# A change to a kernel

A Trainium2 kernel in raw Bass. Each change is traced through the code before it is run; then its result is given, and at the end why.

## The kernel

This version passes the check below. Parts that the changes do not touch are left out, as marked.

~~~python
from contextlib import ExitStack
import concourse.bass as bass
from concourse import mybir
ALU = mybir.AluOpType
ACT = mybir.ActivationFunctionType
AX = mybir.AxisListType
F32 = mybir.dt.float32
F32R = mybir.dt.float32r
BF16 = mybir.dt.bfloat16
U32 = mybir.dt.uint32
I32 = mybir.dt.int32
P = 128
EPS = 1e-5
STATE_FLOOR = -1e38
Z_CAP = 60.0
class Chain:
    def __init__(self, engine, sem, per_round):
        self.engine, self.sem, self.per_round = engine, sem, per_round
    def begin(self, r, n=0):
        self.base, self.n = r * self.per_round, n
    def link(self, ins, alone=None):
        self.n += 1
        ins.then_inc(self.sem, 1)
        self.engine.wait_ge(self.sem, self.base + self.n)
        if alone:
            alone(self.engine)
    def end(self):
        assert self.n == self.per_round, (self.n, self.per_round)
def build_tower(nc, a, out):
    NB, T2, C = a["x"].shape
    T = T2 // 2
    F = a["L0_ffn_upT"].shape[1]
    E = a["L1_ffn_routerT"].shape[1]
    HEADS, HD = 12, C // 12
    KC, CL = 2, C - P
    G = 4
    NG = NB // G
    N = G * T
    SEG, M = G + G // 2, N + N // 2
    SIDES = ((slice(0, G), slice(0, N)), (slice(G, SEG), slice(N, M)))
    FM = F // P
    HJ, HC = 4, HEADS // 4
    ET = 512
    ES = ET // P
    REGION = NB * T + ET
    NF, EH = NB * T * 2 // ET, ET // 2
    NT = NF + E - 1
    MAXT = NB * T // ET
    EARLY = 4
    NFU, NU = NF - EARLY, NT - EARLY
    HB, LB = 2, 4
    CH = 128
    INFO = 8
    ROW = INFO + C + CL
    assert T == P and N == 512 and 2 * CL == P and NT > 2 * LB and EARLY == LB
    seen = N * (NG - 1)
    assert 2 * seen >= E * 3 * ET and seen >= (E - 1) * ET
    rows_in = nc.dram_tensor("expert_rows_in", (E * REGION + ET, ROW), F32).ap()
    total = out.rearrange("b p c -> (b p) c")
    b1_columns = nc.dram_tensor("b1_columns", (E * P, FM), F32).ap()
    with ExitStack() as ctx:
        def sb(name, shape, dt=F32):
            return ctx.enter_context(nc.sbuf_tensor(name, shape, dt))
        ps = ctx.enter_context(nc.psum_tensor("ps", [P, 8, 512], F32))
# ... lines 65 to 71 left out
        def sg(name, shape, dt=F32):
            return towers.enter_context(nc.sbuf_tensor(name, shape, dt))
# ... lines 74 to 99 left out
        def flat(n):
            return buf[n][:, :]
        def steps(n):
            return buf[n][:, :].rearrange("p (s t) -> p s t", t=T)
# ... lines 104 to 128 left out
        before = sg("before", [P, P], BF16)
# ... lines 130 to 188 left out
        most = sg("most", [P, 2])
        most_off = sg("most_off", [1, EARLY])
        taken = sg("taken", [P, 2, E])
        n_seen = sg("n_seen", [P, E])
# ... lines 193 to 227 left out
        def ring(depth, name, shape, dt=F32):
            return [sb(f"{name}{b}", shape, dt) for b in range(depth)]
# ... lines 230 to 235 left out
        x_lo = ring(HB, "x_lo", [P, ET], F32R)
        eb1 = ring(LB, "eb1", [P, FM])
        eb2 = ring(LB, "eb2", [P, C])
        etoken = ring(LB, "etoken", [P, ES], U32)
        eweight = ring(LB, "eweight", [P, ES])
        first_is = ring(LB, "first_is", [P, ES])
        ex = ring(LB, "ex", [P, ES, ROW])
        h_full = sb("h_full", [P, FM, ET])
        h_hi, h_lo = [], []
# ... lines 245 to 266 left out
        S = {n: ctx.enter_context(nc.semaphore(n)) for n in names}
        e_w1 = [ctx.enter_context(nc.semaphore(f"e_w1_{b}")) for b in range(HB)]
        e_w2 = [ctx.enter_context(nc.semaphore(f"e_w2_{b}")) for b in range(HB)]
        e_bias = [ctx.enter_context(nc.semaphore(f"e_bias{b}")) for b in range(LB)]
        N_LOADS, SP_LOADS = 42, 33
        RESULT_LINKS = 2
        W1_LOADS, BIAS_LOADS = 3, 2
        e_rows_in = [ctx.enter_context(nc.semaphore(f"e_rows_in{b}")) for b in range(LB)]
        block = ctx.enter_context(nc.Block())
        def stand_alone(engine):
            engine.sem_inc(S["passed"], 1)
        def filling(g):
            return isinstance(g, int) and g < 3
        def fill_round(i):
            return isinstance(i, int) and 0 <= i < 3
        def after_fill(i):
            return isinstance(i, int) and i == 3
        def wkv_banks(g):
            if not filling(g):
                return dict(r=0, k=0, v=0)
            return dict(r=4, k=0, v=6) if g < 2 else dict(r=6, k=0, v=0)
        def queries_bank(t):
            return ps[:, 7 if t == 0 else 3, 0:HC * P]
        def stages(i):
            if isinstance(i, int):
                return [i - n if 0 <= i - n < NG else None for n in range(-1, 5)]
            return [i - n for n in range(-1, 5)]
        def rounds(engine, round_):
            for i in range(-1, 5):
                round_(i)
            with engine.Fori(5, NG - 1) as i:
                round_(i)
            for i in range(NG - 1, NG + 4):
                round_(i)
        def expert_steps(engine, step, first):
            for j in range(first, LB):
                step((j // LB, j % LB))
            whole = (NF - 2) // LB
            with engine.Fori(1, whole) as i:
                for u in range(LB):
                    step((i, u))
            for j in range(whole * LB, NT + 1):
                step((j // LB, j % LB))
        def shift(t, d):
            i, u = t
            i, u = i + (u + d) // LB, (u + d) % LB
            if isinstance(i, int) and not 0 <= LB * i + u < NT:
                return None
            return (i, u)
        def number(t):
            return LB * t[0] + t[1]
        def uses(t):
            kept = 1 if t[1] % HB == 0 and at_least(t, HB) else 0
            return (LB // HB) * t[0] + t[1] // HB + 1 - kept
        def splits(t, d=0):
            n = number(t) + d
            return n if not isinstance(t[0], int) or n >= HB else n + 1
        def at_least(t, n):
            return not isinstance(t[0], int) or number(t) >= n
        def last_round(i):
            return isinstance(i, int) and i == NG + 2
        def early(j):
            return (j // LB, j % LB)
        def rows_bank(t):
            return 2 if at_least(t, 1) else 0
        def subtiles(t):
            return ES if not isinstance(t[0], int) or number(t) < NF else ES // 2
        def rows_of(t):
            return subtiles(t) * P
        def added(t, d):
            j = number(t) + d + 1
            if not isinstance(t[0], int):
                return 16 * ES * j
            return 16 * (ES * min(j, NF) + ES // 2 * max(j - NF, 0))
        def chunked(w, ap):
            return [(w[:, 0], ap[0:P]), (w[:, 1], ap[CL:C])]
        def paired(w, ap):
            return [(w[:, 0], ap[0:P]), (w[0:CL, 1], ap[P:C]), (w[CL:P, 1], ap[P:C])]
        def compact(bank):
            return ps[:, bank:bank + 2, :].rearrange("p b n -> p (b n)")[:, 2 * N - M:2 * N]
        def row(ap):
            return ap.rearrange("(o n) -> o n", o=1)
        @block.sync
        def _(sp):
            x_view = a["x"].rearrange("b (t two) c -> t b (two c)", two=2)
            sp.dma_start(xt[:, :, :], x_view[:, 0:G, :]).then_inc(S["x_loaded"], 16)
            for dst, src in chunked(w_tok, a["L0_tok_w"]):
                sp.dma_start(dst, src).then_inc(S["tok_in"], 16)
            loads = [
                *paired(w_r, a["L0_attn_WrT"]),
                *paired(w_k, a["L0_attn_WkT"]),
                *paired(w_v, a["L0_attn_WvT"]),
                *paired(w_o, a["L0_attn_WoT"]),
            ]
            for dst, src in loads:
                sp.dma_start(dst, src).then_inc(S["weights_in"], 16)
            half = C // 2
            loads += [
                (chan[0:half, :, 0], a["L0_chan"][:, :, 0]),
                (chan[half:P, :, 0], a["L0_chan"][0:P - half, :, 1]),
                (chan[0:CL, :, 1], a["L0_chan"][P - half:half, :, 1]),
                (chan[CL:P, :, 1], a["L0_chan"][P - half:half, :, 1]),
            ]
            for dst, src in loads[-4:]:
                sp.dma_start(dst, src, allow_slow_non_contiguous=True).then_inc(S["weights_in"], 16)
            later = [
                *chunked(w_qkv[:, :, 0, 0:C], a["L1_attn_WqT"]),
                *chunked(w_qkv[:, :, 1, 0:C], a["L1_attn_WkT"]),
                *chunked(w_qkv[:, :, :, C:C + C // 2],
                         a["L1_attn_WvT"].rearrange("p (two c) -> p two c", two=2)),
            ]
            bv = row(a["L1_attn_bv"]).to_broadcast([P, C])
            later += [(b_raw[:, 0:C // 2], bv[:, 0:C // 2]),
                      (b_raw[:, C // 2:C // 2 + C], row(a["L1_attn_bk"]).to_broadcast([P, C])),
                      (b_raw[:, C // 2 + C:2 * C], bv[:, C // 2:C])]
            for dst, src in later:
                sp.dma_start(dst, src).then_inc(S["weights_in"], 16)
            gaps = []
            for n, name in enumerate(("L1_attn_gq", "L1_attn_gk")):
                heads_in = a[name].rearrange("(c j d) -> j d c", j=HJ, d=HD)
                gaps += [(gam[32 * j:32 * j + HD, n, :], heads_in[j]) for j in range(HJ)]
            sp.wait_ge(S["gaps_zeroed"], 1)
            for dst, src in gaps:
                sp.dma_start(dst, src, allow_slow_non_contiguous=True).then_inc(S["weights_in"], 16)
            sp.dma_start(b1_rows, a["L1_ffn_b1"].rearrange("e (m p) -> (e m) p", p=P)).then_inc(S["b1_in"], 16)
            assert len(loads) + len(later) + len(gaps) == SP_LOADS, (len(loads), len(later), len(gaps))
            def load_x(g):
                sp.wait_ge(S["a_stats"], g)
                sp.dma_start(xt[:, :, :], x_view[:, bass.ds(g * G, G), :]).then_inc(S["x_loaded"], 16)
            total_view = total.rearrange("(b p) c -> p b c", p=T)
            def store_h(g):
                sp.wait_ge(S["hF_ready"], G * (g + 1))
                sp.dma_start(total_view[:, bass.ds(g * G, G), :], resC[:, :, :]).then_inc(S["h_stored"], 16)
            def keep_h(g):
                sp.wait_ge(S["a_stats"], g + 1)
                if not isinstance(g, int) or g > 0:
                    sp.wait_ge(S["hB_ready"], g)
                sp.dma_start(hA_kept[:, :, :], hA[:, :, :]).then_inc(S["h_kept"], 16)
            load_x(1)
            keep_h(0)
            load_x(2)
            keep_h(1)
            load_x(3)
            keep_h(2)
            with sp.Fori(3, NG - 1) as i:
                load_x(i + 1)
                keep_h(i)
                store_h(i - 3)
            keep_h(NG - 1)
            store_h(NG - 4)
            store_h(NG - 3)
            store_h(NG - 2)
            sp.wait_ge(S["pad_tile_ready"], 1)
            sp.dma_start(rows_in[E * REGION:E * REGION + ET, :].rearrange("(p s) c -> p s c", s=ES),
                         pad_tile).then_inc(S["pads_stored"], 16)
            def load_rows(t):
                j, u = number(t), t[1]
                if at_least(t, LB):
                    sp.wait_ge(S["e_picked"], j - LB + 1)
                    sp.wait_ge(S["e_xT_psum"], j - LB + 1)
                at = sp.value_load(tile_row[0:1, bass.ds(j, 1)], min_val=0, max_val=E * REGION)
                sp.dma_start(ex[u][:, 0:subtiles(t), :],
                             rows_in[bass.ds(at, rows_of(t)), :].rearrange("(p s) c -> p s c", s=subtiles(t)))\
                    .then_inc(e_rows_in[u], 16)
            def expert(t):
                return sp.value_load(tile_exp[0:1, bass.ds(number(t), 1)], min_val=0, max_val=E - 1)
            def biases_of(t, e):
                u = t[1]
                if at_least(t, LB):
                    sp.wait_ge(S["e_y"], number(t) - LB + 1)
                sp.dma_start(eb1[u][:, :], b1_columns[bass.ds(e * P, P), :]).then_inc(e_bias[u], 16)
                sp.dma_start(eb2[u][:, :], a["L1_ffn_b2"][bass.ds(e, 1), :].to_broadcast([P, C]))\
                    .then_inc(e_bias[u], 16)
            def load_biases(t):
                biases_of(t, expert(t))
            def load_weights(t):
                j, b = number(t), t[1] % HB
                e = expert(t)
                w1 = a["L1_ffn_w1"]
                if at_least(t, HB):
                    sp.wait_ge(S["w_low"], splits(t, -HB))
                sp.dma_start(w1_raw[b][:, 0, :], w1[bass.ds(e * C, CH), :]).then_inc(e_w1[b], 16)
                for half in range(2):
                    sp.dma_start(w1_raw[b][half * CL:(half + 1) * CL, 1, :],
                                 w1[bass.ds(e * C + CH, CL), :]).then_inc(e_w1[b], 16)
                biases_of(t, e)
                if at_least(t, HB):
                    sp.wait_ge(S["w2_split"], splits(t, -HB))
                sp.dma_start(w2_raw[b][:, :, :],
                             a["L1_ffn_w2"][bass.ds(e * F, F), :].rearrange("(m p) n -> p m n", p=P))\
                    .then_inc(e_w2[b], 16)
            def e_step(t):
                if shift(t, 0):
                    load_rows(t)
                    load_weights(t)
            sp.wait_ge(S["first_ready"], 1)
            sp.wait_ge(S["b1_stored"], 16)
            load_weights(early(0))
            sp.wait_ge(S["scattered"], 16 * 2 * G * (NG - 1))
            load_rows(early(0))
            load_rows(early(1))
            load_weights(early(1))
            load_rows(early(2))
            load_rows(early(3))
            load_biases(early(2))
            store_h(NG - 1)
            load_weights(early(3))
            sp.wait_ge(S["pads_ready"], 1)
            for e in range(E):
                at = sp.value_load(pad_row[0:1, e:e + 1], min_val=e * REGION, max_val=(e + 1) * REGION - ET)
                sp.dma_start(rows_in[bass.ds(at, ET), :].rearrange("(p s) c -> p s c", s=ES),
                             pad_tile).then_inc(S["pads_stored"], 16)
            sp.wait_ge(S["pads_stored"], 16 * (E + 1))
            sp.wait_ge(S["scattered"], 16 * 2 * G * NG)
            sp.wait_ge(S["table_ready"], 1)
            expert_steps(sp, e_step, EARLY)
            sp.wait_ge(S["e_added"], added((0, NT - 1), 0))
        @block.tensor
        def _(pe):
            def transposes(src, bank):
                for t in range(G):
                    for k in range(KC):
                        last = nc.tensor.transpose(ps[:, bank + k, t * T:(t + 1) * T],
                                                   src[:, t, k * CL:k * CL + P], ident[:, :])
                return last
            def rest(n):
                return slice(CL * (1 - n), CL * (1 - n) + CL)
            def tokens_out(bank, xT, w):
                tiles = [(n, t) for t in range(2) for n in range(2)]
                def o(n, t):
                    return ps[:, bank + n, t * C:(t + 1) * C]
                def x(n, t, k):
                    at = k * N + (2 * n + t) * T
                    return xT[:, at:at + T]
                for n, t in tiles:
                    nc.tensor.matmul(o(n, t), x(n, t, n), w[:, n, :], start=(t == 0), stop=False)
                for n, t in tiles:
                    last = nc.tensor.matmul(o(n, t), x(n, t, 1 - n)[rest(n)], w[rest(n), 1 - n, :],
                                            start=False, stop=(t == 1))
                return last
            def transposes_paired(src, bank):
                out = compact(bank)
                for s in range(SEG):
                    last = nc.tensor.transpose(out[:, s * T:(s + 1) * T], src[:, s * T:(s + 1) * T], ident[:, :])
                return last
            def side(n):
                return slice(CL * n, CL * n + CL)
            def channels_out(bank, w, w_diag, rhs):
                out, half = compact(bank), N // 2
                for n in range(2):
                    nc.tensor.matmul(out[:, n * half:(n + 1) * half], w[:, 0, 0:P], rhs[:, n * half:(n + 1) * half],
                                     start=True, stop=False)
                for n in range(2):
                    nc.tensor.matmul(out[side(n), N:M], w[:, 0, P:C], rhs[:, n * half:(n + 1) * half],
                                     start=False, stop=False)
                for n in range(2):
                    nc.tensor.matmul(out[:, n * half:(n + 1) * half], w[side(n), 1, 0:P], rhs[side(n), N:M],
                                     start=False, stop=(n == 0))
                return nc.tensor.matmul(out[:, N:M], w_diag[:, :], rhs[:, N:M], start=False, stop=True)
            def tokens_paired(bank, xT, w):
                tiles = [(n, t) for t in range(2) for n in range(2)]
                def o(n, t):
                    return ps[:, bank + n, t * C:(t + 1) * C]
                for n, t in tiles:
                    at = (2 * n + t) * T
                    nc.tensor.matmul(o(n, t), xT[:, at:at + T], w[:, 0, :], start=(t == 0), stop=False)
                for n, t in tiles:
                    at = N + t * T
                    last = nc.tensor.matmul(o(n, t), xT[side(n), at:at + T], w[side(n), 1, :],
                                            start=False, stop=(t == 1))
                return last
            def a_delta(g):
                pe.wait_ge(S["x_diffed"], g + 1)
                if isinstance(g, int) and g == 0:
                    pe.wait_ge(S["ident_ready"], 1)
                if isinstance(g, int) and 0 < g < 3:
                    pe.wait_ge(S["k_ready"], g)
                elif not isinstance(g, int) or g > 0:
                    pe.wait_ge(S["v_ready"], g)
                transposes(xt, 0).then_inc(S["dT_psum"], 1)
            def a_scores(g):
                pe.wait_ge(S["dT_ready"], g + 1)
                if isinstance(g, int) and g == 0:
                    pe.wait_ge(S["tok_in"], 16 * KC)
                tokens_out(0, dT, w_tok).then_inc(S["tok_psum"], 1)
            def expert_biases():
                pe.wait_ge(S["b1_in"], 16)
                nc.tensor.transpose(ps[0:P, 7, 0:E * FM], b1_rows,
                                    ident[0:E * FM, 0:E * FM]).then_inc(S["b1_psum"], 1)
            def a_hidden(g):
                if isinstance(g, int) and g == 0:
                    expert_biases()
                pe.wait_ge(S["a_hn"], g + 1)
                if not isinstance(g, int) or g > 0:
                    pe.wait_ge(S["hB_ready"], g)
                transposes_paired(hnA, 0).then_inc(S["a_hT_psum"], 1)
            def a_r(g):
                pe.wait_ge(S["xr_ready"], g + 1)
                channels_out(wkv_banks(g)["r"], w_r, w_r_diag, xr).then_inc(S["r_psum"], 1)
            def a_k(g):
                if isinstance(g, int) and g == 0:
                    pe.wait_ge(S["weights_in"], 16 * N_LOADS)
                    pe.wait_ge(S["pool_consts"], 1)
                    pe.wait_ge(S["dve_consts"], 1)
                    pe.wait_ge(S["b1_ready"], 1)
                pe.wait_ge(S["xk_ready"], g + 1)
                if not filling(g):
                    pe.wait_ge(S["tanh_r_ready"], g + 1)
                channels_out(wkv_banks(g)["k"], w_k, w_k_diag, xk).then_inc(S["k_psum"], 1)
            def a_v(g):
                pe.wait_ge(S["xv_ready"], g + 1)
                pe.wait_ge(S["k_ready"], g + 1)
                channels_out(wkv_banks(g)["v"], w_v, w_v_diag, xv).then_inc(S["v_psum"], 1)
            def a_project(g, ga):
                pe.wait_ge(S["sy_ready"], g + 1)
                if ga is not None:
                    pe.wait_ge(S["tanh_ready"], ga + 1)
                tokens_paired(0, sy, w_o).then_inc(S["oproj_psum"], 1)
            def b_transposes(g):
                pe.wait_ge(S["b_hn"], g + 1)
                if not isinstance(g, int) or g > 1:
                    pe.wait_ge(S["hF_ready"], G * (g - 1))
                transposes(hnB, 2).then_inc(S["b_hT_psum"], 1)
            def c_transposes(g):
                pe.wait_ge(S["c_hn"], g + 1)
                if not isinstance(g, int) or g > 0:
                    pe.wait_ge(S["exp_ready"], 2 * G * g - 1)
                transposes(hnC, 4).then_inc(S["c_hT_psum"], 1)
            def r_transposes(g, gc):
                pe.wait_ge(S["r_hn"], g + 1)
                if gc is not None:
                    pe.wait_ge(S["qkv_out"], G * gc + G)
                transposes(hnR, 4).then_inc(S["r_hT_psum"], 1)
            def b_mlp_up(g, m):
                if isinstance(g, int) and g == 0 and m == 0:
                    pe.wait_ge(S["up_split"], 1)
                pe.wait_ge(S["b_low"], g + 1)
                if m >= 2:
                    pe.wait_ge(S["hid_ready"], FM * g + m - 1)
                terms = ((up_hi, hTB), (up_hi, hTB_lo), (up_lo, hTB))
                for n, (w, x) in enumerate(terms):
                    nc.tensor.matmul(ps[:, 2 + m % 2, :], w[:, m % 2, m * P:(m + 1) * P], x[:, m % 2, :],
                                     start=(n == 0), stop=False)
                if m % 2:
                    for n, (w, x) in enumerate(terms):
                        for k in range(2):
                            q = m - 1 + k
                            last = nc.tensor.matmul(ps[:, 2 + k, :], w[rest(k), 1 - k, q * P:(q + 1) * P],
                                                    x[rest(k), 1 - k, :], start=False, stop=(n == 2))
                    last.then_inc(S["up_psum"], 2)
            def b_mlp_down(g, ts):
                pe.wait_ge(S["hid_ready"], FM * g + FM)
                for t in ts:
                    for m in range(FM):
                        last = nc.tensor.matmul(ps[:, 2 + t // 2, (t % 2) * C:(t % 2 + 1) * C],
                                                hid[:, m, t * T:(t + 1) * T], w_down[:, m, :],
                                                start=(m == 0), stop=(m == FM - 1))
                if t == G - 1:
                    last.then_inc(S["down_psum"], 1)
# ... lines 626 to 628 left out
                def o(t, n):
                    return ps[:, 4 + 2 * (t % 2) + n, 0:half]
# ... lines 631 to 647 left out
            def heads_transposed(bank, src, t):
                for c in range(HC):
                    last = nc.tensor.transpose(ps[:, bank, c * P:(c + 1) * P],
                                               src[:, t, HJ * c:HJ * c + HJ, :].rearrange("p h d -> p (h d)"),
                                               ident[:, :])
                return last
            def counts(groups):
                pe.wait_ge(S["base_ready"], groups)
                nc.tensor.matmul(ps[:, 7, 0:E], ones_bf[:, :], run_bf[:, :],
                                 start=True, stop=True).then_inc(S["counts_psum"], 1)
            def c_keys(g, gr):
                if gr is not None:
                    pe.wait_ge(S["slots_ready"], gr + 1)
                pe.wait_ge(S["k_norm"], g + 1)
                if isinstance(gr, int) and gr == NG - 2:
                    counts(gr + 1)
                    pe.wait_ge(S["seen"], 1)
                for t in range(G):
                    heads_transposed(4 + t, kpad, t).then_inc(S["kT_psum"], 1)
            def c_queries(g, t, gb=None):
                if t == 0:
                    pe.wait_ge(S["q_norm"], g + 1)
                    pe.wait_ge(S["kT_ready"], G * g + G)
                else:
                    pe.wait_ge(S["qT_ready"], G * g + t)
                    if gb is not None:
                        pe.wait_ge(S["hC_ready"], gb + 1)
                heads_transposed(7 if t == 0 else 3, qpad, t).then_inc(S["qT_psum"], 1)
# ... lines 676 to 703 left out
            def c_project(g, t):
                pe.wait_ge(S["oT_ready"], G * g + t + 1)
                if t == 0:
                    pe.wait_ge(S["qT_ready"], G * g + G)
                else:
                    pe.wait_ge(S["hF_ready"], G * g + t)
                for c, rows in enumerate((P, C - P + 1)):
                    last = nc.tensor.matmul(ps[:, 3, 0:C], oT[0:rows, t % 2, c, :], w_ao[0:rows, c, :],
                                            start=(c == 0), stop=(c == 1))
                last.then_inc(S["aproj_psum"], 1)
            def r_logits(g):
                pe.wait_ge(S["r_hT"], g + 1)
                for k, rows in enumerate((slice(0, P), rest(0))):
                    for t in range(G):
                        last = nc.tensor.matmul(ps[:, 6, t * E:(t + 1) * E], hTC[rows, k, t * T:(t + 1) * T],
                                                w_router[rows, k, :], start=(k == 0 and t == 0),
                                                stop=(k == KC - 1 and t == G - 1))
                last.then_inc(S["logits_psum"], 1)
# ... lines 722 to 725 left out
                def all_of(ap, n):
                    return ap.rearrange("p (o e) -> p o e", o=1).to_broadcast([P, n, E])
# ... lines 728 to 734 left out
            def e_transposes(t):
                j, u = number(t), t[1]
                pe.wait_ge(e_rows_in[u], (t[0] + 1) * 16)
                if at_least(t, 1):
                    pe.wait_ge(S["x_low"], j)
                    pe.wait_ge(S["e_hid"], FM * (j - 1) + 4)
                for s in range(subtiles(t)):
                    for k in range(2):
                        last = nc.tensor.transpose(ps[:, rows_bank(t) + k, s * P:(s + 1) * P],
                                                   ex[u][:, s, INFO + k * CH:INFO + (k + 1) * CH], ident[:, :])
                last.then_inc(S["e_xT_psum"], 1)
            def e_up(t):
                j, b, n_rows = number(t), t[1] % HB, rows_of(t)
                pe.wait_ge(S["x_low"], j + 1)
                pe.wait_ge(S["w_high"], splits(t))
                pe.wait_ge(S["w_low"], splits(t))
                if at_least(t, 1):
                    pe.wait_ge(S["e_hid"], FM * j)
                for m in range(FM):
                    if m >= 4:
                        pe.wait_ge(S["e_hid"], FM * j + m - 3)
                    if m == 3 and not at_least(t, 1):
                        pe.wait_ge(S["hF_ready"], G * NG)
                    f = slice(m * P, (m + 1) * P)
# ... lines 759 to 764 left out
            def e_down(t):
                j, b = number(t), t[1] % HB
                pe.wait_ge(S["e_hid"], FM * j + FM)
                pe.wait_ge(S["e_hid_low"], FM * j + FM)
                pe.wait_ge(S["w2_split"], splits(t))
                if at_least(t, 1):
                    pe.wait_ge(S["d_exp"], RESULT_LINKS * j)
                else:
# ... lines 773 to 873 left out
            def e_step(t):
                if shift(t, 1):
                    e_up(shift(t, 1))
                if shift(t, 2):
                    e_transposes(shift(t, 2))
                if shift(t, 0):
                    e_down(t)
            expert_steps(pe, e_step, 1)
        @block.scalar
        def _(act):
            def two(bank, rows, cols):
                return ps[0:rows, bank:bank + 2, 0:cols]
            def normalise(dst, src, scale, bias, ts):
                for n, t in enumerate(ts):
                    last = nc.scalar.activation(dst(n), src(n), ACT.Identity, bias=bias[:, t:t + 1],
                                                scale=scale[:, t:t + 1])
                return last
            def ln_out(g, name, dst, src, scale, bias):
                act.wait_ge(S[f"{name}_rstd"], g + 1)
                normalise(lambda t: dst[:, t, :], lambda t: src[:, t, :], scale, bias,
                          range(G)).then_inc(S[f"{name}_hn"], 1)
            def a_out(g):
                act.wait_ge(S["a_rstd"], g + 1)
                normalise(lambda t: hnA[:, t * T:(t + 1) * T], lambda t: hA[:, t, 0:P], rstdA, shiftA, range(G))
                normalise(lambda t: hnA[:, N + t % 2 * T + t // 2 * CL:N + t % 2 * T + (t // 2 + 1) * CL],
                          lambda t: hA[:, t, P:C], rstdA, shiftA, range(G)).then_inc(S["a_hn"], 1)
            def r_out(g):
                if not isinstance(g, int) or g > 0:
                    act.wait_ge(S["scattered"], 16 * 2 * G * g)
                ln_out(g, "r", hnR, resC, rstdR, shiftR)
            def c_residual(g):
                act.wait_ge(S["c_rstd"], g + 1)
                if not isinstance(g, int) or g > 0:
                    act.wait_ge(S["r_hn"], g)
                    act.wait_ge(S["h_stored"], 16 * g)
                normalise(lambda t: resC[:, t, :], lambda t: hC[:, t, :], twiceC, shiftC,
                          range(G)).then_inc(S["res_ready"], 1)
            def heads(ap):
                return ap.rearrange("p (h d) -> p h d", d=HD)
            def c_k_norm(g):
                act.wait_ge(S["qk_rstd"], g + 1)
                normalise(lambda t: kpad[:, t, :, 0:HD], lambda t: heads(qk[:, t, 1, :]), rstd_qk, shift_qk,
                          range(1, 2 * G, 2)).then_inc(S["k_norm"], 1)
            def c_q_norm(g):
                act.wait_ge(S["qk_rstd"], g + 1)
                normalise(lambda t: qpad[:, t, :, 0:HD], lambda t: heads(qk[:, t, 0, :]), rstd_qk, shift_qk,
                          range(0, 2 * G, 2)).then_inc(S["q_norm"], 1)
            def a_delta(g):
                act.wait_ge(S["dT_psum"], g + 1)
                nc.scalar.activation(dT.rearrange("p (k n) -> p k n", k=KC), two(0, P, N),
                                     ACT.Copy).then_inc(S["dT_ready"], 1)
            def a_scores(g):
                act.wait_ge(S["tok_psum"], g + 1)
                nc.scalar.activation(tanh_d.rearrange("p (h t) c -> p h (t c)", h=2), two(0, P, 2 * C),
                                     ACT.Tanh, scale=0.5).then_inc(S["tanh_ready"], 1)
            def expert_biases():
                act.wait_ge(S["b1_psum"], 1)
                nc.scalar.activation(b1_cols, ps[0:P, 7, 0:E * FM], ACT.Copy).then_inc(S["b1_ready"], 1)
                act.wait_ge(S["b1_ready"], 1)
                act.dma_start(b1_columns.rearrange("(e p) m -> p e m", p=P),
                              b1_cols.rearrange("p (e m) -> p e m", m=FM)).then_inc(S["b1_stored"], 16)
            def a_hidden(g):
                act.wait_ge(S["a_hT_psum"], g + 1)
                nc.scalar.activation(hTA[:, :, 1:T + 1], compact(0).rearrange("p (s t) -> p s t", t=T),
                                     ACT.Copy).then_inc(S["a_hT"], 1)
            def a_gate(g):
                act.wait_ge(S["r_psum"], g + 1)
                nc.scalar.activation(tanh_r[:, :], compact(wkv_banks(g)["r"]), ACT.Tanh, scale=0.5).then_inc(S["tanh_r_ready"], 1)
            def a_kv(g, name, dst):
                if isinstance(g, int) and g == 0 and name == "k":
                    expert_biases()
                    act.wait_ge(S["weights_in"], 16 * N_LOADS)
                    act.wait_ge(S["dve_consts"], 1)
                act.wait_ge(S[f"{name}_psum"], g + 1)
                nc.scalar.activation(dst[:, :], compact(wkv_banks(g)[name]), ACT.Copy).then_inc(S[f"{name}_ready"], 1)
            def a_keep_exp(g):
                act.wait_ge(S["keep_arg"], g + 1)
                nc.scalar.activation(keep[:, :, 1:T], keep[:, :, 1:T], ACT.Exp).then_inc(S["keep_ready"], 1)
            def a_take_exp(g):
                act.wait_ge(S["take_arg"], g + 1)
                nc.scalar.activation(take, take, ACT.Exp).then_inc(S["take_ready"], 1)
            def a_z_exp(g):
                act.wait_ge(S["z_ready"], g + 1)
                nc.scalar.activation(z_s, z_s, ACT.Exp).then_inc(S["zexp_ready"], 1)
            def transposed(g, name, dst, bank):
                act.wait_ge(S[f"{name}_hT_psum"], g + 1)
                nc.scalar.activation(dst[:, :, :], two(bank, P, N), ACT.Copy).then_inc(S[f"{name}_hT"], 1)
            def b_gelu(g, m):
                if isinstance(g, int) and g == 0 and m == 0:
                    act.wait_ge(S["b1_stored"], 16)
                act.wait_ge(S["up_psum"], FM * g + m + 1)
                nc.scalar.activation(hid[:, m, :], ps[:, 2 + m % 2, :], ACT.Gelu,
                                     bias=b_up[:, m:m + 1]).then_inc(S["hid_ready"], 1)
            def c_qkv(g, t):
                act.wait_ge(S["qkv_psum"], G * g + t + 1)
                if not isinstance(g, int) or g > 0:
                    act.wait_ge(S["vpad_ready"], G * (g - 1) + t + 1)
                bank = 4 + 2 * (t % 2)
                nc.scalar.activation(qk[:, t, :, :], two(bank, P, C), ACT.Copy)
                nc.scalar.activation(v_s[:, t, :].rearrange("p (two c) -> p two c", two=2),
                                     ps[:, bank:bank + 2, C:C + C // 2], ACT.Copy).then_inc(S["qkv_out"], 1)
            def c_queries(g, t):
                act.wait_ge(S["qT_psum"], G * g + t + 1)
                nc.scalar.activation(qT[:, t % 2, :], queries_bank(t), ACT.Copy).then_inc(S["qT_ready"], 1)
            def c_exps(g, t, half):
                act.wait_ge(S["max_ready"], 2 * (G * g + t) + half + 1)
                for j in (2 * half, 2 * half + 1):
                    for c in range(HC):
                        last = nc.scalar.activation(probs[:, t % 2, HJ * c + j, :], ps[:, 4 + j, c * P:(c + 1) * P],
                                                    ACT.Exp, bias=nmax[:, t, j, c:c + 1],
                                                    accum_out=psums[:, t, HJ * c + j:HJ * c + j + 1])
                last.then_inc(S["exp_ready"], 1)
            def c_values(g, t):
                act.wait_ge(S["oT_psum"], G * g + t + 1)
                nc.scalar.activation(oT[:, t % 2, 0, :], ps[:, 2, 0:P], ACT.Copy)
                nc.scalar.activation(oT[0:C - P, t % 2, 1, :], ps[0:C - P, 2, P:2 * P],
                                     ACT.Copy).then_inc(S["oT_ready"], 1)
            def r_twice(g):
                act.wait_ge(S["r_hn"], g + 1)
                nc.scalar.activation(hnR_twice, hnR[:, :, CH:C], ACT.Copy).then_inc(S["r_twice"], 1)
            def r_gap(g):
                act.wait_ge(S["gap_ready"], g + 1)
                if not isinstance(g, int) or g > 0:
                    act.wait_ge(S["scattered"], 16 * 2 * G * g)
                nc.scalar.activation(rowR[:, :, 0], gap[:, :], ACT.Tanh, scale=-0.5).then_inc(S["egap_ready"], 1)
            def e_weights(t):
                b = t[1] % HB
                act.wait_ge(e_w1[b], uses(t) * 16 * W1_LOADS)
                if at_least(t, HB):
                    act.wait_ge(S["e_up_psum"], FM * (number(t) - HB + 1))
                nc.scalar.activation(w1_hi[b][:, :, :], w1_raw[b][:, :, :], ACT.Copy).then_inc(S["w_high"], 1)
            def e_rows(t):
                b = t[1] % HB
                act.wait_ge(S["e_xT_psum"], number(t) + 1)
                if at_least(t, HB):
                    act.wait_ge(S["e_up_psum"], FM * (number(t) - HB + 1))
                nc.scalar.activation(x_hl[b][:, :, 0:rows_of(t)], ps[:, rows_bank(t):rows_bank(t) + 2, 0:rows_of(t)],
                                     ACT.Copy).then_inc(S["x_high"], 1)
            def e_gelu(t, ms=range(FM)):
                j, u, b, n = number(t), t[1], t[1] % HB, rows_of(t)
                for m in ms:
                    act.wait_ge(S["e_up_psum"], FM * j + m + 1)
                    if m == 0:
                        act.wait_ge(e_bias[u], (t[0] + 1) * 16 * BIAS_LOADS)
                        if at_least(t, HB):
                            act.wait_ge(S["e_down_psum"], j - HB + 1)
                    if at_least(t, 1):
                        act.wait_ge(S["e_hid_low"], FM * (j - 1) + m + 1)
                    nc.scalar.activation(h_full[:, m, 0:n], ps[:, m % 4, 0:n], ACT.Gelu, bias=eb1[u][:, m:m + 1])
# ... lines 1023 to 1130 left out
            def e_step(t):
                if shift(t, 2):
                    e_weights(shift(t, 2))
                if shift(t, 1):
                    e_gelu(shift(t, 1))
                if shift(t, 2):
                    e_rows(shift(t, 2))
            expert_steps(act, e_step, 3)
        @block.gpsimd
        def _(pool):
# ... lines 1141 to 1188 left out
            def r_tokens(g):
                tokens.begin(g)
                if isinstance(g, int) and g == 0:
                    pool.wait_ge(S["weights_in"], 16 * N_LOADS)
                    pool.wait_ge(S["dve_consts"], 1)
                if not isinstance(g, int) or g > 0:
                    pool.wait_ge(S["scattered"], 16 * 2 * G * g)
                    stand_alone(pool)
                tokens.link(nc.gpsimd.tensor_copy(rowR[:, :, 4], token_f[:, :]), stand_alone)
                tokens.link(nc.gpsimd.tensor_scalar(token_f[:, :], token_f[:, :], float(N), None, ALU.add))
                tokens.end()
# ... lines 1200 to 1210 left out
            def e_weights(t):
                b = t[1] % HB
                pool.wait_ge(S["w_high"], splits(t))
                if at_least(t, HB):
                    pool.wait_ge(S["e_up_psum"], FM * (number(t) - HB + 1))
                nc.gpsimd.tensor_tensor(w1_lo[b][:, :, :], w1_raw[b][:, :, :], w1_hi[b][:, :, :].bitcast(F32),
                                        ALU.subtract).then_inc(S["w_low"], 1)
            def e_add(t):
                j, u, b = number(t), t[1], t[1] % HB
                pool.wait_ge(S["e_y"], j + 1)
                if at_least(t, 1):
                    pool.wait_ge(S["e_added"], added(t, -1))
                stand_alone(pool)
# ... lines 1224 to 1228 left out
            def scattered_late(g):
                return not isinstance(g, int) or 0 <= g < NG - 2
# ... lines 1231 to 1244 left out
            def e_step(t):
                if shift(t, 2):
                    e_weights(shift(t, 2))
                if shift(t, -1):
                    e_add(shift(t, -1))
            pool.wait_ge(S["h_stored"], 16 * NG)
            expert_steps(pool, e_step, 1)
        @block.vector
        def _(dve):
# ... lines 1254 to 1305 left out
            def statistics(chain, src, st, mv, n):
                for t in range(n):
                    last = nc.vector.bn_stats(st[:, t, :], src(t))
                chain.link(last, stand_alone)
                for t in range(n):
                    last = nc.vector.bn_aggr(mv[:, t, :], st[:, t, :])
                return last
            def a_delta(g):
                dve.wait_ge(S["x_loaded"], 16 * (g + 1))
                nc.vector.tensor_tensor(delta, xt[:, :, 0:C], xt[:, :, C:2 * C],
                                        ALU.subtract).then_inc(S["x_diffed"], 1)
                if isinstance(g, int) and g == 0:
                    zeros()
            def a_tokens(g):
                dve.wait_ge(S["tanh_ready"], g + 1)
                if not isinstance(g, int) or g > 0:
                    dve.wait_ge(S["h_kept"], 16 * g)
                tok.begin(g)
                tok.link(nc.vector.scalar_tensor_tensor(tanh_d, tanh_d, 1.0, delta, ALU.add, ALU.mult))
                tok.link(nc.vector.scalar_tensor_tensor(hA[:, :, :], tanh_d, 0.5, xt[:, :, C:2 * C],
                                                        ALU.mult, ALU.add))
                statistics(tok, lambda t: hA[:, t, :], statsA, mvA, G).then_inc(S["a_stats"], 1)
# ... lines 1328 to 1356 left out
            def a_fraction_args(g):
                wkv.begin(g, 1)
                for k, (_, cols) in enumerate(SIDES):
                    last = nc.vector.scalar_tensor_tensor(z_s[:, cols], k_s[:, cols], chan[:, 1, k:k + 1],
                                                          o_s[:, cols], ALU.add, ALU.subtract)
                wkv.link(last)
                z_steps = steps(0)
                nc.vector.tensor_scalar(z_steps[:, :, 1:T], z_steps[:, :, 1:T], Z_CAP, None, ALU.min)
                nc.vector.memset(z_steps[:, :, 0:1], Z_CAP).then_inc(S["z_ready"], 1)
            def a_scan_p(g):
                wkv.begin(g, 2)
                dve.wait_ge(S["take_ready"], g + 1)
                dve.wait_ge(S["v_ready"], g + 1)
                wkv.link(nc.vector.tensor_tensor(take_v, take, v_c[:, :], ALU.mult))
                dve.wait_ge(S["keep_ready"], g + 1)
                nc.vector.tensor_tensor_scan(p_s[:, 1:M + 1], keep_flat, take_v, 0.0, ALU.mult, ALU.add)
            def a_scan_q(g):
                wkv.begin(g, 3)
                wkv.link(nc.vector.tensor_tensor_scan(q_s[:, 1:M + 1], keep_flat, take, 0.0, ALU.mult, ALU.add))
            def a_denominator(g):
                wkv.begin(g, 4)
                dve.wait_ge(S["zexp_ready"], g + 1)
                wkv.link(nc.vector.tensor_tensor(keep_flat, z_s, q_s[:, 0:M], ALU.add))
            def a_numerator(g):
                wkv.begin(g, 6)
                wkv.link(nc.vector.tensor_tensor(take_v, z_s, v_c[:, :], ALU.mult))
                wkv.link(nc.vector.tensor_tensor(take_v, take_v, p_s[:, 0:M], ALU.add))
            def a_reciprocal(g, n):
                q = M // 4
                last = nc.vector.reciprocal(keep_flat[:, n * q:(n + 1) * q], keep_flat[:, n * q:(n + 1) * q])
                if n == 3:
                    wkv.begin(g, 5)
                    wkv.link(last)
            def a_gate(g):
                dve.wait_ge(S["tanh_r_ready"], g + 1)
                wkv.begin(g, 8)
                wkv.link(nc.vector.scalar_tensor_tensor(take, tanh_r[:, :], 1.0, take_v, ALU.add, ALU.mult))
                wkv.end()
                nc.vector.tensor_tensor(sy[:, :], take, keep_flat, ALU.mult).then_inc(S["sy_ready"], 1)
            def a_residual(g):
                dve.wait_ge(S["oproj_psum"], g + 1)
                dve.wait_ge(S["h_kept"], 16 * (g + 1))
                nc.vector.scalar_tensor_tensor(
                    hB[:, :, :].rearrange("p (h t) c -> p h (t c)", h=2), ps[:, 0:2, 0:2 * C], 0.5,
                    hA_kept[:, :, :].rearrange("p (h t) c -> p h (t c)", h=2), ALU.mult,
                    ALU.add).then_inc(S["hB_ready"], 1)
            def ln_stats(g, name, src, st, mv):
                chain = lns[name]
                chain.begin(g)
                statistics(chain, lambda t: src[:, t, :], st, mv, G).then_inc(S[f"{name}_stats"], 1)
                chain.end()
            def b_mlp_add(g, gc):
                dve.wait_ge(S["down_psum"], g + 1)
                if gc is not None:
                    dve.wait_ge(S["res_ready"], gc + 1)
                nc.vector.tensor_tensor(hC[:, :, :].rearrange("p (h t) c -> p h (t c)", h=2), ps[:, 2:4, 0:2 * C],
                                        hB[:, :, :].rearrange("p (h t) c -> p h (t c)", h=2),
                                        ALU.add).then_inc(S["hC_ready"], 1)
                dve.wait_ge(S["hC_ready"], g + 1)
                ln_stats(g, "c", hC, statsC, mvC)
            def b_stats(g):
                dve.wait_ge(S["hB_ready"], g + 1)
                ln_stats(g, "b", hB, statsB, mvB)
            def c_qk_stats(g):
                dve.wait_ge(S["qkv_out"], G * g + G)
                qkc.begin(g)
                statistics(qkc, lambda n: qk[:, n // 2, n % 2, :], stats_qk, mv_qk, 2 * G).then_inc(S["qk_stats"], 1)
                qkc.end()
            def up_halves():
                dve.wait_ge(S["weights_in"], 16 * N_LOADS)
                nc.vector.tensor_copy(up_hi[:, :, :], up_raw).then_inc(S["up_high"], 1)
                dve.wait_ge(S["up_high"], 1)
                nc.vector.tensor_tensor(up_lo[:, :, :], up_raw, up_hi[:, :, :].bitcast(F32),
                                        ALU.subtract).then_inc(S["up_split"], 1)
            def b_low(g):
                dve.wait_ge(S["b_hT"], g + 1)
                nc.vector.tensor_tensor(hTB_lo[:, :, :], ps[:, 2:4, :], hTB[:, :, :].bitcast(F32),
                                        ALU.subtract).then_inc(S["b_low"], 1)
            def c_keys(g, t):
                dve.wait_ge(S["kT_psum"], G * g + t + 1)
                nc.vector.tensor_tensor(kT[:, t, :].rearrange("p (c k) -> p c k", k=P),
                                        ps[:, 4 + t, 0:HC * P].rearrange("p (c k) -> p c k", k=P),
                                        gamma[:, :].rearrange("p (c o) -> p c o", o=1).to_broadcast([P, HC, P]),
                                        ALU.mult).then_inc(S["kT_ready"], 1)
            def c_max(g, t, half):
                dve.wait_ge(S["scores_psum"], 2 * (G * g + t) + half + 1)
                nc.vector.tensor_reduce(nmax[:, t, 2 * half:2 * half + 2, :],
                                        ps[:, 4 + 2 * half:6 + 2 * half, 0:HC * P]
                                        .rearrange("p j (c q) -> p j c q", q=P),
                                        AX.X, ALU.max, negate=True).then_inc(S["max_ready"], 1)
# ... lines 1447 to 1476 left out
            def pad_fill():
                table.begin(0)
                link = table.link
                dve.wait_ge(S["a_stats"], NG)
                link(nc.vector.memset(pad_tile, 0.0))
                nc.vector.tensor_copy(pad_tile[:, :, 4], pad_token[:, :]).then_inc(S["pad_tile_ready"], 1)
            def count_seen():
                dve.wait_ge(S["counts_psum"], 1)
                nc.vector.tensor_copy(n_seen[:, :], ps[:, 7, 0:E]).then_inc(S["seen"], 1)
                dve.wait_ge(S["seen"], 1)
            def first_tiles():
# ... lines 1488 to 1502 left out
                nc.vector.memset(place_in[:, :], 0.0)
                nc.vector.tensor_copy(tile_exp[:, 0:EARLY], expert_of[0:1, 0:EARLY])
                nc.vector.scalar_tensor_tensor(tile_row[:, 0:EARLY], expert_of[0:1, 0:EARLY], float(REGION), most_off[:, :],
                                               ALU.mult, ALU.add).then_inc(S["first_ready"], 1)
                nc.vector.tensor_copy(mth[:, :, :], mth_i[:, :, :])
# ... lines 1508 to 1557 left out
            def e_weights(t):
                b = t[1] % HB
                w2_chain.begin(splits(t) - 1)
                dve.wait_ge(e_w2[b], uses(t) * 16)
                if at_least(t, HB):
                    dve.wait_ge(S["e_down_psum"], number(t) - HB + 1)
                w2_chain.link(nc.vector.tensor_copy(w2_hl[b][:, :, 0:C], w2_raw[b][:, :, :]))
                w2_chain.end()
                nc.vector.tensor_tensor(w2_hl[b][:, :, C:2 * C], w2_raw[b][:, :, :], w2_hl[b][:, :, 0:C].bitcast(F32),
                                        ALU.subtract).then_inc(S["w2_split"], 1)
            def e_low(t, ms=range(FM)):
                j, b, n = number(t), t[1] % HB, rows_of(t)
                for m in ms:
                    dve.wait_ge(S["e_hid"], FM * j + m + 1)
                    nc.vector.tensor_tensor(h_lo[b][:, m, 0:n], h_full[:, m, 0:n], h_hi[b][:, m, 0:n].bitcast(F32),
                                            ALU.subtract).then_inc(S["e_hid_low"], 1)
            def e_rows(t):
                b, n = t[1] % HB, rows_of(t)
                dve.wait_ge(S["x_high"], number(t) + 1)
                nc.vector.tensor_tensor(x_lo[b][:, 0:n], ps[:, rows_bank(t), 0:n], x_hl[b][:, 0, 0:n].bitcast(F32), ALU.subtract)
                nc.vector.tensor_tensor(x_hl[b][CL:P, 1, 0:n], ps[CL:P, rows_bank(t) + 1, 0:n], x_hl[b][CL:P, 1, 0:n].bitcast(F32),
                                        ALU.subtract).then_inc(S["x_low"], 1)
            def e_pick(t):
                j, u, n = number(t), t[1], subtiles(t)
                pick_chain.begin(j)
                dve.wait_ge(e_rows_in[u], (t[0] + 1) * 16)
                if at_least(t, LB):
                    dve.wait_ge(S["e_added"], added(t, -LB))
                pick_chain.link(nc.vector.tensor_tensor(first_is[u][:, 0:n], ex[u][:, 0:n, 2],
                                                       expert_of[:, bass.ds(j, 1)].to_broadcast([P, n]),
# ... lines 1588 to 1594 left out
            def e_result(t):
                u, b, n = t[1], t[1] % HB, subtiles(t)
                exp_chain.begin(number(t))
                dve.wait_ge(S["e_down_psum"], number(t) + 1)
                dve.wait_ge(e_bias[u], (t[0] + 1) * 16 * BIAS_LOADS)
                if at_least(t, HB):
                    dve.wait_ge(S["e_added"], added(t, -HB))
                dve.wait_ge(S["e_picked"], number(t) + 1)
                exp_chain.link(nc.vector.tensor_tensor(
                    ey[b][:, 0:n, :], ps[:, 4:4 + n, 0:C],
# ... lines 1605 to 1632 left out
            def round_(i):
# ... lines 1634 to 1641 left out
                if isinstance(gs, int) and gs == NG - 1:
                    e_low(early(0), (4, 5))
                    e_weights(early(1))
                    for j in range(EARLY):
                        e_pick(early(j))
                if gb is not None: a_reciprocal(gb, 3)
# ... lines 1648 to 1697 left out
            def per(ap, n, shape):
                return ap.rearrange("p (o e) -> p o e" if n else "p (e o) -> p e o", o=1).to_broadcast(shape)
# ... lines 1700 to 1741 left out
            for n, tiles in ((0, 3.0), (1, 1.0)):
                nc.vector.tensor_scalar(begun[:, n, :], exp_f[:, :], most[:, n:n + 1], tiles * ET, ALU.is_equal, ALU.mult)
            nc.vector.tensor_scalar(expert_of[:, EARLY:NT], exp_f[:, :], float(E - 1), None, ALU.min)
            link(nc.vector.scalar_tensor_tensor(off_f[:, :], exp_f[:, :], float(REGION), off_f[:, :],
                                                ALU.mult, ALU.add))
            nc.vector.tensor_copy(tile_exp[:, EARLY:NT], expert_of[0:1, EARLY:NT])
            link(nc.vector.tensor_tensor(off_f[:, :], off_f[:, :], base_f[:, :], ALU.add))
            for n in range(2):
                link(nc.vector.tensor_tensor(off_f[:, :], off_f[:, :], begun[:, n, :], ALU.add))
            link(nc.vector.tensor_copy(tile_row[:, EARLY:NT], off_f[0:1, :]))
            dve.sem_inc(S["table_ready"], 1)
            table.end()
            e_result(early(1))
            def e_step(t):
                if shift(t, 1):
                    e_low(shift(t, 1))
                if shift(t, 2):
                    e_rows(shift(t, 2))
                if shift(t, 1):
                    e_weights(shift(t, 1))
                if shift(t, 0):
                    if at_least(t, EARLY):
                        e_pick(t)
                    e_result(t)
            expert_steps(dve, e_step, 2)
def kernel(**inputs):
# ... lines 1768 to 1773 left out
    def chunks(v):
        return v.reshape(2, -1).T
# ... lines 1776 to 1797 left out
    for name, v in laid.items():
        v = _np.ascontiguousarray(v)
        arrays[f"in_{name}"] = v
        args[name] = nc.dram_tensor(f"in_{name}", v.shape, _mybir.dt.from_np(v.dtype), kind="ExternalInput").ap()
    B, T2, C = w["x"].shape
    out = nc.dram_tensor("out_0", (B, T2 // 2, C), _mybir.dt.float32, kind="ExternalOutput").ap()
# ... lines 1804 to 1806 left out
~~~

## The check

Each version is built for the chip and then run in the instruction-level simulator with its race detector on. The run must end, and the outputs must be finite and agree with the reference within bounds. A version can fail by a data race, a semaphore race, a deadlock, NaN or inf, wrong values, a read of memory that it has not written, or a refusal by the build. The simulator fills memory that was never written with NaN and refuses most reads of bytes that still belong to an earlier tile.

## Change 1, to the kernel above

~~~diff
--- before.py
+++ after.py
@@ -439,7 +439,7 @@
                     .then_inc(e_bias[u], 16)
             def load_biases(t):
                 biases_of(t, expert(t))
-            def load_weights(t):
+            def load_up(t):
                 j, b = number(t), t[1] % HB
                 e = expert(t)
                 w1 = a["L1_ffn_w1"]
@@ -450,15 +450,27 @@
                     sp.dma_start(w1_raw[b][half * CL:(half + 1) * CL, 1, :],
                                  w1[bass.ds(e * C + CH, CL), :]).then_inc(e_w1[b], 16)
                 biases_of(t, e)
+            def load_down(t):
+                b = t[1] % HB
+                e = expert(t)
                 if at_least(t, HB):
                     sp.wait_ge(S["w2_split"], splits(t, -HB))
                 sp.dma_start(w2_raw[b][:, :, :],
                              a["L1_ffn_w2"][bass.ds(e * F, F), :].rearrange("(m p) n -> p m n", p=P))\
                     .then_inc(e_w2[b], 16)
+            def load_weights(t):
+                load_up(t)
+                load_down(t)
+            def unrolled(t):
+                return isinstance(t[0], int) and number(t) >= LB * ((NF - 2) // LB)
             def e_step(t):
                 if shift(t, 0):
                     load_rows(t)
-                    load_weights(t)
+                    load_up(t)
+                    if not unrolled(t):
+                        load_down(t)
+                if unrolled(t) and unrolled(shift(t, -1)):
+                    load_down(shift(t, -1))
             sp.wait_ge(S["first_ready"], 1)
             sp.wait_ge(S["b1_stored"], 16)
             load_weights(early(0))
~~~

### Trace

1. The diff, in order.
   - Hunk 1 renames `load_weights` to `load_up`. Its body up to `biases_of(t, e)` stays: `w1_raw[b]`, `e_w1[b]`, the wait on `w_low`, and the biases `eb1[u]`, `eb2[u]` on `e_bias[u]`.
   - Hunk 2 moves the `w2_raw[b]` load into `load_down(t)`, with its own `expert(t)`, the wait on `w2_split` and the increment of `e_w2[b]`.
   - It adds a wrapper `load_weights` that calls both, and a predicate `unrolled`.
   - In `e_step`, unrolled steps issue the w2 load of tile t-1 after rows, w1 and biases of tile t. Looped steps keep the old order.

2. Names first. `load_down` no longer sees the `e` of `load_up`. It has `e = expert(t)` and `b = t[1] % HB`, and `j` is not used in it. In `load_up`, `j` becomes an unused local, which is harmless. `load_weights(early(0))`, `(early(1))` and `(early(3))` run `load_up` then `load_down`: w1, biases, wait (for `early(3)` only), w2. That is the former instruction order plus one repeated `value_load`.

3. Is every w2 loaded exactly once? Sizes: NF = NB·128·2/512 = 2·NG. NB and E are not printed, so take a trial NG = 8, E = 4, which satisfies both printed asserts (2·3584 ≥ 6144 and 3584 ≥ 1536). Then NF = 16, NT = 19, whole = 14 // 4 = 3.
   - `expert_steps(sp, e_step, EARLY)`: `range(4, 4)` is empty, `Fori(1, 3)` covers tiles 4..11, and the tail is `range(12, 20)`.
   - In the loop `t[0]` is not an int, so `unrolled(t)` is False. `load_down(t)` runs in place and the second `if` short-circuits. Tiles 4..11 are loaded.
   - Step 12: `unrolled` holds, and 12 is not loaded. `shift((3,0), -1)` = (2,3), number 11, and 11 >= 12 is False. Tile 11 is not loaded twice.
   - Step 13 loads w2 of 12. Step 18 loads 17.
   - Step 19: `shift(t, 0)` is None since 19 < 19 is False, so no rows and no w1. `shift(t, -1)` = 18, unrolled, so w2 of 18 is loaded.
   The threshold `LB * ((NF - 2) // LB)` is exactly `whole * LB`, so the join holds for any NG. Once each, with none missing.

4. Can `unrolled(shift(t, -1))` receive None and index it? None needs number(t)-1 outside 0..NT-1. In the tail, t-1 runs from 11 to 18. It never does.

5. Do buffer and count match for the delayed load? For t = 13 the call is `load_down((3,0))`, so b = 0, and the wait is `splits((3,0), -2)` = 10. Splits count as tile 0→1, tile 1→2, tile 2 kept, tile 3→3, and tile n→n after that, so value 10 is tile 10's split, the last user of `w2_raw[0]`. `w2_split` is incremented by the subtract, which reads `w2_raw[b]` after the linked `tensor_copy` that also reads it. Both reads are finished. The wait travelled with the DMA.

6. Can two DMAs on one `e_w2[b]` be in flight together? The Trainium skill's DMA page warns that two DMAs sharing a semaphore can fill each other's count. Tile 12's load follows `w2_split` of tile 10, which Vector reaches only after `dve.wait_ge(e_w2[b], uses(t) * 16)` for tile 10. Check of the value: uses((3,0)) = 2·3+0+1-1 = 6. Loads into b = 0 are tiles 0, 4, 6, 8, 10, 12, and the sixth is tile 12. The full 16 of each earlier load has arrived, so no two increments compete.

7. Did any later SP instruction lean on the `w2_split` wait that now comes later? In the tail, between its old and new place, SP issues rows, w1 and biases of tile t.
   - Rows into `ex[u]` wait `e_picked` and `e_xT_psum` at t-3, their readers of tile t-4 as far as printed.
   - w1 waits `w_low` with `splits(t, -HB)`. Pool subtracts only after `w_high`, so Scalar's and Pool's reads of `w1_raw` are both covered.
   - `eb1`, `eb2` wait `e_y` at t-3. The result of tile t-4 waits `e_down_psum`, and `e_down` waits `e_hid`, so the Gelu readers of `eb1[u]` are behind it too.
   Each write has its own wait. Lines in `e_result`, `e_pick` and `e_down` are left out, but their semaphores and positions are unchanged.

8. Deadlock is the real question: w2 of tile t-1 now sits behind the waits for tile t. Does any of them need w2 of t-1? Consumer: Vector `e_weights(t-1)`, in its step t-2. Take t = 14, so w2 of 13 is used in Vector step 12.
   - `e_picked >= 11`: tile 10's pick, Vector step 10. Earlier than step 12.
   - `e_xT_psum >= 11`: PE transposes of tile 10 come in PE step 8, needing `x_low` and `e_hid` of tile 9.
   - `w_low >= splits = 12`: tile 12's w1 split, Pool step 10. It needs `w_high` of 12 (Scalar step 10) and `e_up_psum` of tile 10 (PE step 9). w1 of 12 was issued in SP step 12, before this.
   - Pool before step 10's `e_weights` has finished `e_add` of tile 8, which needs `e_y` of tile 8 only.
   - `e_y >= 11`: tile 10's result, Vector step 10, after `e_weights(11)` in that same step.
   The last item reaches furthest: it needs w2 of tile 11.

9. Is w2 of 11 issued by then? It is in the loop, issued in SP step 11. In general, waits at SP step t need Vector step t-4 finished, hence w2 of t-3, issued in SP step t-2. That precedes step t. PE `e_down(t-4)` needs `w2_split` of tile t-4 only; PE step order puts `e_up(t-3)` before it, which needs w1 of t-3, issued at SP step t-3. Scalar step t-4 does `e_weights(t-2)`, then `e_gelu(t-3)`, whose `e_bias` came at SP step t-3. No chain returns to w2 of t-1.

10. Are the last trips sound? SP step 19 waits only `w2_split >= splits(18,-2)` = 16, tile 16, Vector step 15. That step needs w2 of 16, issued in SP step 17. Then `load_down(18)` serves Vector step 17. Afterwards SP waits `e_added`, the final count. It closes.

11. New operand: `value_load(tile_exp[...])` is repeated. `tile_exp[:, 0:EARLY]` is ordered by `first_ready`, and the rest by the `table_ready` wait before `expert_steps`. Nothing printed writes it later. With the trial size there are 3 + 4 + 7 = 14 more loads of a register. Whether the builder recycles registers is not shown, so that remains a small doubt and no finding. No memory is added, and the DMA shape is identical.

12. Weighing: coverage of w2 is exact, semaphores count in the same order per buffer, and each wait remains with its DMA. The riskiest new access is the late DMA into `w2_raw[b]` for t-1, closed by `sp.wait_ge(S["w2_split"], splits(t, -HB))`. The riskiest wait is `e_y` ahead of it, closed by the four-tile distance in step 9. Register use of the doubled `value_load` is the residual risk. The forecast is that the version should pass.

Verdict before the run: it passes the check (chance of passing: 87 in 100).

### Result

The version passed the check. It also gave the right result on a Trainium2 chip.

## Why change 1 passed

A near version failed with a data race:

~~~text
RaceCondition: Single-core race (core 0)
READ(w2_raw1) without proper synchronization with prior op WRITE(w2_raw1) that updates e_w2_1 to 48, but this READ only waited on e_w2_1 >= 32. The prior op is SDMA packets on HWDGE queue of SP (qSPDynamicHW) engines 0,1,2,3,4,5,6,7,8,9,10,11,12,13,14,15 (#123 on engine 0).
Prior Instruction I-596 :  SP DMACopy out=[dt.float32@w2_raw1_set:[[1152, 128], [192, 6], [1, 192]], R64[SP_bcreg0_lo:SP_bcreg0_hi]] in=[dt.float32@in_L1_ffn_w2_set:R[SP_tmp_594][[192, 128], [24576, 6], [1, 192]], R64[SP_bcreg0_lo:SP_bcreg0_hi]] queue=qSPDynamicHW mode=Copy oob_is_err=True cce_op=AluOpType.bypass single_packet=False ant_dge_precooked=True  update:S[e_w2_1]+=16
[cut]
~~~

From that version to this one:

~~~diff
--- before.py
+++ after.py
@@ -462,9 +462,13 @@
                 load_up(t)
                 load_down(t)
+            def unrolled(t):
+                return isinstance(t[0], int) and number(t) >= LB * ((NF - 2) // LB)
             def e_step(t):
                 if shift(t, 0):
                     load_rows(t)
                     load_up(t)
-                if shift(t, -1) and at_least(shift(t, -1), EARLY):
+                    if not unrolled(t):
+                        load_down(t)
+                if unrolled(t) and unrolled(shift(t, -1)):
                     load_down(shift(t, -1))
             sp.wait_ge(S["first_ready"], 1)
~~~

The riskiest place is a join where tile numbers stop or start being Python ints. `at_least` returns True for any symbolic tile, so a guard such as `at_least(shift(t, -1), EARLY)` is decided when the code is built and cannot exclude the loop's first trip. In the near version, body position (i, 0) asks for (i-1, 3). At i = 1 that is tile 3, whose w2 `load_weights(early(3))` had already loaded.

Bank 1 takes tile 1 (`e_w2_1` = 16), tile 3 (32), then the duplicate (48). Vector's tile 3 read waits `uses((0, 3)) * 16` = 32. That matches the message: the write to 48 against a read that waited for 32. The read instruction is cut off, so `e_weights` of tile 3 is likely. The duplicate's own wait, `splits` with -2, is 3 - 2 = 1, which the split of tile 0 alone meets, so it protects nothing.

Here the loop body loads its own tile, and `unrolled(t) and unrolled(shift(t, -1))` lets only int tiles from `LB * ((NF - 2) // LB)` on be deferred. No duplicate arises at either join, and each late DMA keeps `sp.wait_ge(S["w2_split"], splits(t, -HB))`. The rule comes from the code and the message. This version passed in the simulator and on the chip.

The trace in hindsight. Step 3 decided it by counting loads across the loop and tail; steps 8 to 10 closed the deadlock question. Step 3's "Once each, with none missing" is loose: tile 2 has no load and reuses tile 0's, as step 5's "tile 2 kept" says. Step 2's "`j` becomes an unused local" is false: the old `load_weights` did not use `j` either, and nothing depends on it. Step 8's "needs `e_y` of tile 8 only" is false: `e_add` also waits `e_added` at `added(t, -1)`. Step 9's "needs `w2_split` of tile t-4 only" is false: `e_down` also waits `e_hid`, `e_hid_low` and `d_exp`. None of these waits leads to w2 of t-1. Steps 7 to 9 rest partly on left-out lines of `e_result`, `e_pick` and `e_add`. The pass settles step 11's doubt about 14 more register loads: 3 + 4 + 7 for the trial size.

To carry over. When a load is deferred by one step in a schedule with a peeled head, a dynamic loop and an unrolled tail, count the loads per buffer at both joins, and check what each guard returns for a symbolic index.
